# A change to a kernel

A Trainium2 kernel in raw Bass for eight cores. Each change is traced through the code before it is run; then its result is given, and at the end why.

## The inputs

The reference program's inputs, by name, type and shape, before any split over the cores:

~~~text
L0_attn_u: float32 [8, 1024, 512]
L0_attn_in_w: float32 [512, 1536]
L0_attn_in_b: float32 [1536]
L0_attn_short_w: float32 [1536, 3]
L0_attn_short_b: float32 [1536]
L0_attn_mlp_w1: float32 [3, 64]
L0_attn_mlp_b1: float32 [64]
L0_attn_mlp_w2: float32 [64, 64]
L0_attn_mlp_b2: float32 [64]
L0_attn_mlp_w3: float32 [64, 64]
L0_attn_mlp_b3: float32 [64]
L0_attn_mlp_wo: float32 [64, 512]
L0_attn_freq: float32 [1, 64]
L0_attn_filt_bias: float32 [512]
L0_attn_out_w: float32 [512, 512]
L0_attn_out_b: float32 [512]
L0_ffn_router_w: float32 [16, 512]
L0_ffn_router_b: float32 [16]
L0_ffn_w1: float32 [2048, 512]
L0_ffn_b1: float32 [2048]
L0_ffn_w2: float32 [512, 2048]
L0_ffn_b2: float32 [512]
~~~

## The kernel

This version passes the check below. Parts that the changes do not touch are left out, as marked.

~~~python
from contextlib import ExitStack
import numpy as np
import concourse.bass as bass
from concourse import mybir
F32 = mybir.dt.float32
F16 = mybir.dt.float16
ALU = mybir.AluOpType
ACT = mybir.ActivationFunctionType
AX_X = mybir.AxisListType.X
P = 128
NCORES, L, D = 8, 1024, 512
NI, FILT = 3 * D, 64
KD = D // P
NG = D // P
NJ = NI // P
NT = L // P
HF = 512
NCH, NTT = L // HF, HF // P
HID, NE, TOPK = 2048, 16, 4
EPS = 1e-5
NHALF, W = 2, D // 2
GH = NG // NHALF
# ... lines 23 to 28 stand in the diff
SW, SK, SV, SY = 64.0, 64.0, 64.0, 64.0
ORDER = (8, 4, 9, 5, 10, 6, 11, 7, 0, 1, 2, 3)
def build(nc, a, out):
    ctx = ExitStack()
    with ctx:
        def sb(name, offset, shape, dt):
            return nc.alloc_sbuf_tensor_at(name, shape, dt, offset=offset)
        def sem(name):
            return ctx.enter_context(nc.semaphore(name))
        def wait(eng, s, n):
            if n > 0:
                eng.wait_ge(s, n)
        K = 1024
        XS = 384
        XT = XS + 16 * K
        INW = XT + 16 * K
        R56 = INW + 24 * K
        FM = R56 + 24 * K + 64
        IM = FM + 12800
        KH = IM + 12800
        X0 = KH + 34 * K
        KS = X0 + 16 * K
        VX = KS + 16 * K
        Z32 = VX + 16 * K
        ZHL = Z32 + 16 * K
        END = ZHL + 16 * K
        assert END <= 224 * K
        x_sb = sb("x_sb", XS, [P, NT, D], F32)
        xt_hi, xt_lo = (sb(n, XT + 8 * K * i, [P, KD, L], F16) for i, n in enumerate(("xt_hi", "xt_lo")))
        inw_hi, inw_lo = (sb(n, INW + 12 * K * i, [P, KD, NI], F16) for i, n in enumerate(("inw_hi", "inw_lo")))
# ... lines 59 to 66 stand in the diff
        x0 = sb("x0", X0, [P, NG, L], F32)
        ks = sb("ks", KS, [P, NHALF, NT, W], F32)
        xs = sb("xs", KS, [P, NHALF, NT, W], F32)
        xn = [sb(f"xn{i}", VX + 2 * K * i, [P, D], F32) for i in range(4)]
        vx = sb("vx", VX, [P, NG, L], F32)
        f_a, f_n, f_r, f_h = (sb(n, Z32 + 2 * K * i, [P, HF], F32) for i, n in enumerate(("f_a", "f_n", "f_r", "f_h")))
        zt_w1 = sb("zt_w1", ZHL, [3, L + FILT], F32)
        zt, fw1 = zt_w1[:, 0:L], zt_w1[:, L:L + FILT]
# ... lines 75 to 91 stand in the diff
        yconv = sb("yconv", R56 + 8 * K, [P, NT, GH, P], F32)
        g_at = (FM, XT)
        g_hi = [sb(f"g_hi{h}", g_at[h], [P, GH, L], F16) for h in range(NHALF)]
        g_lo = [sb(f"g_lo{h}", g_at[h] + 4 * K, [P, GH, L], F16) for h in range(NHALF)]
        wst = [sb(f"wst{i}", at, [P, 1024], F32) for i, at in enumerate(
            (XT + 8 * K, XT + 12 * K, FM + 8 * K, IM + 4 * K, KH + 8 * K, KH + 12 * K))]
        w1_hi, w1_lo = (sb(n, INW + 16 * K * i, [P, KD, HID], F16) for i, n in enumerate(("w1_hi", "w1_lo")))
        ow_hi, ow_lo = (sb(n, R56 + 16 * K + 4 * K * i, [P, KD, D], F16) for i, n in enumerate(("ow_hi", "ow_lo")))
        w2_hi, w2_lo = (sb(n, KH + 16 * K * i, [P, NE, D], F16) for i, n in enumerate(("w2_hi", "w2_lo")))
        xres = sb("xres", ZHL, [P, NT, D], F32)
        ht_hi = [sb(f"ht_hi{m}", X0 + 8 * K * m, [P, KD, HF], F16) for m in range(NCH)]
        ht_lo = [sb(f"ht_lo{m}", X0 + 8 * K * m + 4 * K, [P, KD, HF], F16) for m in range(NCH)]
        NHB = 4
        hid_hi = [sb(f"hid_hi{i}", KS + 2 * K * i, [P, HF], F16) for i in range(NHB)]
        hid_lo = [sb(f"hid_lo{i}", KS + 2 * K * i + K, [P, HF], F16) for i in range(NHB)]
        xn2 = [sb(f"xn2_{i}", KS + 8 * K + 2 * K * i, [P, D], F32) for i in range(2)]
# ... lines 108 to 133 left out
        ps = ctx.enter_context(nc.psum_tensor("ps", [P, 8 * HF], F32))
# ... lines 135 to 138 left out
        x_in = [sem(f"x_in{t}") for t in range(NT)]
        const_in, filt_in, decay_in, fwd_in, inv_in = (sem(n) for n in ("const_in", "filt_in", "decay_in", "fwd_in",
                                                                      "inv_in"))
        inw_in = [sem(f"inw_in{k}") for k in range(KD)]
        eps_d, pad0, tabs = sem("eps_d"), sem("pad0"), sem("tabs")
        st_d, ag_d, sd_d, rs_d, nm_d, xn_d, go = (sem(n) for n in ("st_d", "ag_d", "sd_d", "rs_d", "nm_d", "xn_d", "go"))
        xt_t, xt_h, xt_l = sem("xt_t"), sem("xt_h"), sem("xt_l")
        sw_set = sem("sw_set")
        inw_s, inw_h, inw_l = sem("inw_s"), sem("inw_h"), sem("inw_l")
        f_mm, f_dve, f_sin, k_mm, k_tap, k_fb = (sem(n) for n in ("f_mm", "f_dve", "f_sin", "k_mm", "k_tap", "k_fb"))
# ... lines 149 to 157 stand in the diff
        w_h, w_l = sem("w_h"), sem("w_l")
        b1_in, b1_s, sm_in, rw_h, rw_l, w_s = (sem(n) for n in ("b1_in", "b1_s", "sm_in", "rw_h", "rw_l", "w_s"))
        xr_in = [sem(f"xr_in{t}") for t in range(NT)]
        ob_in, xr_b, xr_b2 = sem("ob_in"), sem("xr_b"), sem("xr_b2")
        op_mm, x1_d, st2, ag2, sd2, rs2, xn_2 = (sem(n) for n in ("op_mm", "x1_d", "st2", "ag2", "sd2", "rs2", "xn_2"))
        ht_t, ht_h, ht_l = sem("ht_t"), sem("ht_h"), sem("ht_l")
        ro_mm, ro_ev, tk, pk_d = (sem(n) for n in ("ro_mm", "ro_ev", "tk", "pk_d"))
        f1, f2, h_r, h_h, h_l, o_d, o_st = (sem(n) for n in ("f1", "f2", "h_r", "h_h", "h_l", "o_d", "o_st"))
        ND, NP_ = 13, 8
        NDI, NPI = 21, 9
        ODD_SUMS = (0, 2, 4, 6, 8, 12)
        X_BANK = (0, 1, 2, 3, 0, 1, 7, 6)
# ... lines 170 to 197 left out
        def wait_piece_room(eng, i):
# ... lines 199 to 203 left out
            if i == OW_N + 1:
                eng.wait_ge(pt_d, NHALF * NPAIR)
# ... lines 206 to 210 left out
        B_RO, B_XT, B_HID, B_ACC = (7, 2), 2, (0, 1, 3), 4
        OP_BANK, FIRST_XT = (0, 1, 6, 7, 4, 5, 2, 3), (0, 1, 6, 7)
        def tile_at(what, e):
            t, rest = divmod(e - PLAN[what], 2)
# ... lines 215 to 217 left out
        def _(sp):
            for t in range(NT):
                sp.dma_start(x_sb[:, t, :], a["x"][t * P:(t + 1) * P, :]).then_inc(x_in[t], 16)
# ... lines 221 to 228 stand in the diff
                if i == OW_N:
                    sp.wait_ge(up_mm, NJ)
                if i == OW_N + 2:
                    sp.wait_ge(fw_mm, 4 * NPAIR)
                if i == OW_N + 3:
                    sp.wait_ge(iv_mm, 2 * NG)
                if i >= OW_N + NST:
# ... lines 236 to 243 stand in the diff
            for t in range(NT):
                sp.dma_start(xres[:, t, :], a["x"][t * P:(t + 1) * P, :]).then_inc(xr_in[t], 16)
            for dst, name in ((out_b, "out_b"), (b2, "b2")):
                sp.dma_start(dst[:, :], a[name].partition_broadcast(P)).then_inc(ob_in, 16)
            load_piece(OW_N + 3)
            sp.wait_ge(ib_d, 2 * NDI)
            sp.wait_ge(ib_p, 2 * NPI)
            sp.dma_start(rw_f[:, :, :], a["rwt"].rearrange("(k p) n -> p k n", p=P)).then_inc(sm_in, 16)
            sp.dma_start(rb[:, :], a["rb"].partition_broadcast(P)).then_inc(sm_in, 16)
            sp.dma_start(restart[:, :], a["restart"].partition_broadcast(P)).then_inc(sm_in, 16)
            for i in range(OW_N + NST, NW):
                load_piece(i)
            for n in range(NT):
                m, t = divmod(n, NTT)
                sp.wait_ge(o_d, (m * NE + NE - 1) * NTT + t + 1)
                sp.dma_start(out[n * P:(n + 1) * P, :], xres[:, n, :]).then_inc(o_st, 16)
            sp.wait_ge(o_st, 16 * NT)
        @block.tensor
        def _(pe):
            mm = nc.tensor.matmul
            def mm3(o, s, m, start, stop):
                mm(o, s[0], m[0], start=start, stop=False)
                mm(o, s[0], m[1], start=False, stop=False)
                return mm(o, s[1], m[0], start=False, stop=stop)
            def filter_layer(n):
                if n:
                    pe.wait_ge(f_sin, n)
                for c in range(2):
                    cs = slice(FILT * c, FILT * (c + 1))
                    if n == 0:
                        last = mm(bank(6)[cs, :], fw1[:, :], zt[:, c * HF:(c + 1) * HF], start=True, stop=True)
                    else:
                        last = mm(bank(6)[cs, :], (fw2, fw3)[n - 1][cs, :], f_h[cs, :], start=True, stop=True)
                last.then_inc(f_mm, 1)
            def transpose_x(t):
# ... lines 279 to 284 left out
                for k in range(KD):
                    last = nc.tensor.transpose(bank(X_BANK[t])[:, k * P:(k + 1) * P], xn[t % 4][:, k * P:(k + 1) * P],
                                               ident[:, :])
                last.then_inc(xt_t, 1)
            def project_part(s, k, halves=range(2)):
                j, b = ORDER[s], up_bank(s)
                js = slice(j * P, (j + 1) * P)
                for c in halves:
                    cs = slice(c * HF, (c + 1) * HF)
                    last = mm3(bank(b + c), (inw_hi[:, k, js], inw_lo[:, k, js]), (xt_hi[:, k, cs], xt_lo[:, k, cs]),
                               k == 0, k == KD - 1)
                if k == KD - 1 and 1 in halves:
                    last.then_inc(up_mm, 1)
            def project(s):
                if s == NJ - 1:
                    pe.wait_ge(pt_d, 2 * NPAIR - 1)
                else:
                    wait(pe, up_ev, s - 1)
                for k in range(KD):
                    project_part(s, k)
            def taps(j):
                pe.wait_ge(xt_l, min(j + 5, NT))
                wait(pe, k_tap, j - 3)
                c, q = divmod(j, NT // 2)
                cs = slice(FILT * c, FILT * (c + 1))
                mm(bank(TAP_BANK[j % 4]), f_h[cs, q * P:(q + 1) * P], fwo[cs, :], start=True, stop=True).then_inc(k_mm, 1)
            def transpose_vx(h, r):
                pe.wait_ge(vx_p, GH * (h + 1))
                if h == 0:
                    pe.wait_ge(k_ev, 3 + r)
                else:
                    pe.wait_ge(k_ev, 7 + r)
                for j in range(4):
                    for g in range(GH):
                        at = pair_bank(r) * HF + j * W + g * P
                        last = nc.tensor.transpose(ps[:, at:at + P],
# ... lines 321 to 356 stand in the diff
                b = 2 + 2 * (i % 2)
                cs = slice(gi * P, (gi + 1) * P)
                for k in range(4):
                    pos = 4 * c + k
# ... lines 361 to 369 stand in the diff
            pe.wait_ge(const_in, 16)
            for t in range(4):
                transpose_x(t)
# ... lines 373 to 386 left out
            for s in range(2):
                for k in range(KD):
                    pe.wait_ge(inw_h, k + 1)
                    pe.wait_ge(inw_l, k + 1)
# ... lines 391 to 397 stand in the diff
            for r in range(2):
                transpose_vx(0, r)
            for s in range(5, 8):
                project(s)
            for n in range(NPAIR, 2 * NPAIR):
# ... lines 403 to 408 left out
            for n in range(2 * NPAIR + 2, 3 * NPAIR):
                forward(n)
            project(9)
            for n in range(3 * NPAIR, 3 * NPAIR + 2):
                forward(n)
# ... lines 414 to 420 stand in the diff
            project(NJ - 1)
            for i in range(5, 8):
                inverse(i)
            def out_high(n, g):
                h, gi = divmod(g, GH)
                high = g_hi[h][:, gi, n * P:(n + 1) * P]
                mm(bank(OP_BANK[n]), high, ow_hi[:, g, :], start=g == 0, stop=False)
                mm(bank(OP_BANK[n]), high, ow_lo[:, g, :], start=False, stop=False)
            def out_low(n, g):
                h, gi = divmod(g, GH)
                last = mm(bank(OP_BANK[n]), g_lo[h][:, gi, n * P:(n + 1) * P], ow_hi[:, g, :],
                          start=False, stop=g == NG - 1)
                if g == NG - 1:
                    last.then_inc(op_mm, 1)
            def transpose_h(m, t, b):
                n = m * NTT + t
                pe.wait_ge(xn_2, n + 1)
                if b == B_XT:
                    wait(pe, ht_h, n)
                    wait(pe, ht_l, n)
# ... lines 441 to 443 left out
                for k in range(KD):
                    last = nc.tensor.transpose(bank(b)[:, k * P:(k + 1) * P], xn2[t % 2][:, k * P:(k + 1) * P],
                                               ident[:, :])
                last.then_inc(ht_t, 1)
            def route(m):
                pe.wait_ge(ht_h, (m + 1) * NTT)
                pe.wait_ge(ht_l, (m + 1) * NTT)
                for t in range(NTT):
                    ts = slice(t * P, (t + 1) * P)
                    for k in range(KD):
                        last = mm3(bank(B_RO[m])[:, t * NE:(t + 1) * NE], (ht_hi[m][:, k, ts], ht_lo[m][:, k, ts]),
                                   (rw_hi[:, k, :], rw_lo[:, k, :]), k == 0, k == KD - 1)
                last.then_inc(ro_mm, 1)
            def mlp_in(n, first=0, end=NTT):
                m, e = divmod(n, NE)
                es, ts = slice(e * P, (e + 1) * P), slice(first * P, end * P)
                wait(pe, h_r, n - 2)
# ... lines 461 to 467 left out
                for k in range(KD):
                    last = mm3(bank(B_HID[n % 3])[:, ts], (w1_hi[:, k, es], w1_lo[:, k, es]),
                               (ht_hi[m][:, k, ts], ht_lo[m][:, k, ts]), k == 0, k == KD - 1)
                if end == NTT:
                    last.then_inc(f1, 1)
# ... lines 473 to 536 left out
        def _(act):
            fn = nc.scalar.activation
# ... lines 539 to 542 left out
            def norm_x(t):
                act.wait_ge(nm_d, t // 4 + 1)
                wait(act, xt_t, t - 3)
# ... lines 546 to 551 left out
            def sine(n):
                act.wait_ge(f_dve, 6 * n + 6)
                fn(f_h[:, :], f_r[:, :], ACT.Sin).then_inc(f_sin, 1)
            def split_inw(k):
                act.wait_ge(inw_s, k + 1)
                fn(inw_hi[:, k, :], inw_f[:, k, :], ACT.Copy).then_inc(inw_h, 1)
            def evacuate(s):
                j = ORDER[s]
                src = bank(up_bank(s), 2)
                act.wait_ge(up_mm, s + 1)
                if s < NJ - 1:
                    if s >= 4:
                        act.wait_ge(cv_2, s - 3 if s < 6 else s - 1)
                    fn(up_of(s)[:, :], src, ACT.Identity, bias=in_b[:, j:j + 1], scale=1.0 / SW)
                else:
                    act.wait_ge(up_mm, NJ)
                    for k in range(2):
                        fn(up_last[k][:, :], src, ACT.Identity, bias=tap_bias[k][:, j:j + 1],
                           scale=tap_scale[k][:, j:j + 1])
                g = j % NG
                if j < NG:
                    act.wait_ge(k_tap, NT)
                    if g == NG // 2:
                        act.wait_ge(py_d, 2)
                    acc = x0[:, g, :]
                else:
                    wait(act, vx_p, g - 1)
                    acc = (acc_x1, acc_v)[j // NG - 1][g % 2][:, :]
                fn(acc, src, ACT.Identity, bias=t1_bias[:, j:j + 1], scale=t1_scale[:, j:j + 1]).then_inc(up_ev, 1)
            def take_vx(h, r):
                act.wait_ge(vx_t, 2 * h + r + 1)
                act.wait_ge(bf_d, ND * (h + 1))
# ... lines 584 to 618 stand in the diff
                h, gi = divmod(g, GH)
                act.wait_ge(g_d, g + 1)
                act.wait_ge(fw_mm, 4 * NPAIR)
                if h:
                    act.wait_ge(cv_2, NJ)
                fn(g_hi[h][:, gi, :].rearrange("p (j q) -> p j q", j=NT), yconv[:, :, gi, :], ACT.Copy).then_inc(g_h, 1)
            def split_w(i):
                wait_piece_room(act, i)
                at, turn = place(i)
                act.wait_ge(w_in[at], 16 * turn)
                fn(staged(i), staged(i), ACT.Copy, scale=SW).then_inc(w_s, 1)
                act.wait_ge(w_s, i + 1)
                fn(piece_parts(i)[0], staged(i), ACT.Copy).then_inc(w_h, 1)
# ... lines 632 to 654 left out
            for k in range(2, KD):
                split_inw(k)
            act.wait_ge(tabs, 8)
# ... lines 658 to 703 stand in the diff
            for i in range(5, 7):
                take_iv(i)
            split_g(0)
            take_iv(7)
# ... lines 708 to 716 left out
            def hidden(n):
                act.wait_ge(f1, n + 1)
                wait(act, h_l, n - 1)
                fn(relu[n % 2][:, :], bank(B_HID[n % 3]), ACT.Relu, bias=b1[:, n % NE:n % NE + 1]).then_inc(h_r, 1)
                act.wait_ge(h_r, n + 1)
                wait(act, f2, (n - NHB + 1) * NTT)
                fn(hid_hi[n % NHB][:, :], relu[n % 2][:, :], ACT.Copy).then_inc(h_h, 1)
            act.wait_ge(sm_in, 16 * 3)
            fn(rw_hi[:, :, :], rw_f[:, :, :], ACT.Copy, scale=SW).then_inc(rw_h, 1)
# ... lines 726 to 750 left out
        def _(dve):
            v = nc.vector
            tt, stt = v.tensor_tensor, v.scalar_tensor_tensor
# ... lines 754 to 785 left out
            def filter_layer(n):
# ... lines 787 to 791 left out
                v.tensor_scalar(f_n[:, :], f_n[:, :], ROUND, None, ALU.subtract).then_inc(f_dve, 1)
                dve.wait_ge(f_dve, 6 * n + 3)
                wait(dve, f_sin, n)
                stt(f_r[:, :], f_n[:, :], -TWO_PI_HI, f_a[:, :], ALU.mult, ALU.add).then_inc(f_dve, 1)
                dve.wait_ge(f_dve, 6 * n + 4)
                stt(f_r[:, :], f_n[:, :], -TWO_PI_LO, f_r[:, :], ALU.mult, ALU.add).then_inc(f_dve, 1)
# ... lines 798 to 804 left out
            def short_conv(s):
                j = ORDER[s]
                g = j % NG
                acc = x0[:, g, :] if j < NG else (acc_x1, acc_v)[j // NG - 1][g % 2][:, :]
                dve.wait_ge(up_ev, s + 1)
                stt(acc[:, 1:], up_of(s)[:, 0:L - 1], short_w[:, 3 * j + 1:3 * j + 2], acc[:, 1:], ALU.mult, ALU.add) \
                    .then_inc(cv_1, 1)
                dve.wait_ge(cv_1, s + 1)
                stt(acc[:, 2:], up_of(s)[:, 0:L - 2], short_w[:, 3 * j:3 * j + 1], acc[:, 2:], ALU.mult, ALU.add) \
                    .then_inc(cv_2, 1)
            def take_taps(j):
                dve.wait_ge(k_mm, j + 1)
                tt(ks[:, :, j, :], bank(TAP_BANK[j % 4]).rearrange("p (h c) -> p h c", h=NHALF),
                   decay[:, j, :].rearrange("p (h c) -> p h c", h=NHALF), ALU.mult).then_inc(k_tap, 1)
            def butterfly(tr, between=None):
                at = ND * tr
# ... lines 821 to 824 left out
                odd = t_m[:, 0:6, :].rearrange("p (r s) w -> p s r w", r=2)[:, 1:3, :, :]
                ends = t_m[:, 6:10, :].rearrange("p (r s) w -> p s r w", r=2)
                at_2, at_6 = FREQ.index(2), FREQ.index(6)
                f73 = slice(FREQ.index(7), FREQ.index(1), -2)
                def done(inst):
                    inst.then_inc(bf_d, 1)
                if tr == 0:
                    dve.wait_ge(k_fb, 2)
                elif tr >= 2:
                    dve.wait_ge(xs_ev, 2 * (tr - 1))
                done(tt(m13, x[:, 1:4, :], x[:, 7:4:-1, :], ALU.subtract))
                done(tt(n13, x[:, 1:4, :], x[:, 7:4:-1, :], ALU.add))
                dve.wait_ge(bf_d, at + 2)
                done(stt(plus, m2n2, C2, x[:, 0:5:4, :], ALU.mult, ALU.add))
                done(stt(minus, m2n2, -C2, x[:, 0:5:4, :], ALU.mult, ALU.add))
                dve.wait_ge(bf_d, at + 4)
                done(stt(m2n2, m3n1, TAN, m1n3, ALU.mult, ALU.add))
# ... lines 842 to 874 stand in the diff
                dve.wait_ge(fw_mm, n + 1)
                if i == 0:
                    dve.wait_ge(k_ev, 2 * NPAIR)
                    dve.wait_ge(kn_d, 4)
                    dve.wait_ge(vx_t, 2)
                if i == 3:
                    dve.wait_ge(vx_t, 4)
                wait(dve, py_d, i - 1)
                for k in range(2):
                    spec = spec_k[:, 2 * p:2 * p + 2, k:k + 1, hs].to_broadcast([P, 2, 2, W])
                    last = tt(prod(i)[k][:, :, :, :], x, spec, ALU.mult)
                    last.then_inc(pt_1, 1)
                dve.wait_ge(pt_1, 2 * i + 2)
                if p == 0:
                    last = tt(prod(i)[0][0:1, 0, 1, :], x[0:1, 0, 1, :], nyq_k[0:1, hs], ALU.mult)
# ... lines 890 to 900 stand in the diff
            filter_layer(0)
            stats_x(1)
            filter_layer(1)
# ... lines 904 to 910 left out
            for j in range(NT):
# ... lines 912 to 928 left out
                if j == 5:
                    dve.wait_ge(tabs, 4)
                    taps_w = short_w.rearrange("p (j k) -> p k j", k=3)
                    for k, shift in enumerate((1, 0)):
                        v.tensor_scalar(tap_scale[k][:, :], taps_w[:, shift, :], 1.0 / SW, None, ALU.mult).then_inc(tabs, 1)
                        tt(tap_bias[k][:, :], in_b, taps_w[:, shift, :], ALU.mult).then_inc(tabs, 1)
# ... lines 935 to 945 stand in the diff
            nyquist(0)
# ... lines 947 to 973 stand in the diff
                dve.wait_ge(cv_2, NJ - NG + g + 1)
                y = yconv[:, :, gi, :]
                stt(y, y, SY / L, x0[:, g, :].rearrange("p (j q) -> p j q", j=NT), ALU.mult, ALU.mult).then_inc(g_d, 1)
            def split_g(g):
                h, gi = divmod(g, GH)
                dve.wait_ge(g_h, g + 1)
                g_parts = [v[h][:, gi, :].rearrange("p (j q) -> p j q", j=NT) for v in (g_lo, g_hi)]
                tt(g_parts[0], yconv[:, :, gi, :], g_parts[1], ALU.subtract) \
                    .then_inc(g_l, 1)
            def inverse_butterfly(h):
                at, base = NDI * h, NPI * h
# ... lines 985 to 993 left out
                def done(inst):
                    inst.then_inc(ib_d, 1)
                C_, D_, PV, UQ, W1_, W3_, E0 = 0, 1, 2, 4, 6, 7, 8
                S17, D17, S35, D35, A, B = ODD_SUMS
                d17s35, d35s17 = slice(D17, S35 + 2, 3), slice(D35, S17, -5)
                dve.wait_ge(iv_ev, 4 * (h + 1))
                if h == 0:
# ... lines 1001 to 1009 stand in the diff
                dve.wait_ge(ib_d, at + 4)
                done(tt(e(slice(E0, E0 + 4, 3)), e(slice(C_, C_ + 2)), x[:, FREQ.index(4), :, :], ALU.add))
                done(tt(e(slice(E0 + 1, E0 + 3)), e(slice(C_, C_ + 2)), x[:, FREQ.index(4), :, :], ALU.subtract))
                done(tt(e(W1_), e(UQ), e(PV + 1), ALU.subtract))
                done(tt(e(W3_), e(UQ), e(PV + 1), ALU.add))
                dve.wait_ge(ib_p, base + 4)
                done(stt(o(slice(A + 1, B + 1, 3)), o(d35s17), TAN, o(d17s35), ALU.mult, ALU.add))
                done(stt(o(slice(A + 3, B + 3, 3)), o(d17s35), -TAN, o(d35s17), ALU.mult, ALU.add))
                dve.wait_ge(ib_d, at + 8)
                wait(dve, g_l, GH * h)
                wait(dve, g_h, GH * h)
# ... lines 1021 to 1024 left out
                dve.wait_ge(ib_d, at + 10)
                dve.wait_ge(ib_p, base + NPI - 1)
                done(tt(o(slice(3, 6)), o(slice(A + 1, A + 4)), o(slice(B, B + 3)), ALU.add))
                dve.wait_ge(ib_d, at + 15)
# ... lines 1029 to 1042 left out
            def residual(m, t, b):
# ... lines 1044 to 1047 left out
                stt(x1, bank(b), 1.0 / (SY * SW), x1, ALU.mult, ALU.add).then_inc(x1_d, 1)
# ... lines 1049 to 1051 left out
            def norm_h(m, t):
                n = m * NTT + t
                wait(dve, ht_t, n - 1)
                v.tensor_scalar(xn2[t % 2][:, :], xres[:, n, :], mv2[:, 2 * n:2 * n + 1], rs2_t[:, n:n + 1],
                                ALU.subtract, ALU.mult).then_inc(xn_2, 1)
# ... lines 1057 to 1061 left out
            def top4(m):
                def by_tile(x):
                    return x[:, :].rearrange("p (t e) -> p t e", t=NTT)
                at = 6 * m
# ... lines 1066 to 1069 left out
                for t in range(NTT):
                    last = v.max(top8[:, 8 * t:8 * t + 8], lg[:, t * NE:(t + 1) * NE])
# ... lines 1072 to 1154 left out
        def _(pool):
            g_ = nc.gpsimd
            tt, stt = g_.tensor_tensor, g_.scalar_tensor_tensor
            def product(g):
# ... lines 1159 to 1161 left out
                tt(vx[:, g, :], acc_v[g % 2][:, :], acc_x1[g % 2][:, :], ALU.mult).then_inc(vx_p, 1)
            def butterfly(tr):
                at = NP_ * tr
                x = (ks, ks, xs, xs)[tr][:, tr % 2, :, :]
                A, B = t_ab[:, 0:4, :], t_ab[:, 4:8, :]
                def done(inst):
                    inst.then_inc(bf_p, 1)
                if tr == 0:
# ... lines 1170 to 1172 left out
                elif tr >= 2:
                    pool.wait_ge(xs_ev, 2 * (tr - 1))
                wait(pool, bf_d, ND * tr)
# ... lines 1176 to 1187 stand in the diff
                acc = x0[:, NG - 1, :]
                pool.wait_ge(up_ev, NJ)
# ... lines 1190 to 1208 stand in the diff
                S17, D17, S35, D35, A, B = ODD_SUMS
                def o(n):
                    return o_t[:, n, :]
                def done(inst):
                    inst.then_inc(ib_p, 1)
                pool.wait_ge(iv_ev, 4 * (h + 1))
                if h:
                    pool.wait_ge(ib_d, NDI * h)
                f1_, f3_, f5_, f7_ = (x[:, FREQ.index(f), :, :] for f in (1, 3, 5, 7))
                done(tt(o_t[:, S17:S17 + 2, :], f1_, f7_, ALU.add))
                done(tt(o_t[:, D17:D17 + 2, :], f1_, f7_, ALU.subtract))
                done(tt(o_t[:, S35:S35 + 2, :], f3_, f5_, ALU.add))
                done(tt(o_t[:, D35:D35 + 2, :], f3_, f5_, ALU.subtract))
                pool.wait_ge(ib_p, at + 4)
                done(tt(o(A), o(S17), o(S35), ALU.add))
                done(tt(o(A + 2), o(S17), o(S35), ALU.subtract))
                done(tt(o(B + 1), o(D17 + 1), o(D35 + 1), ALU.add))
                done(tt(o(B + 3), o(D17 + 1), o(D35 + 1), ALU.subtract))
                pool.wait_ge(ib_p, at + NPI - 1)
                pool.wait_ge(ib_d, NDI * h + 10)
                done(tt(o(slice(0, 3)), o(slice(A + 1, A + 4)), o(slice(B, B + 3)), ALU.subtract))
            def split_w(i):
                pool.wait_ge(w_h, i + 1)
                hi, lo = piece_parts(i)
                tt(lo, staged(i), hi, ALU.subtract).then_inc(w_l, 1)
# ... lines 1234 to 1238 left out
            def split_inw(k):
                pool.wait_ge(inw_h, k + 1)
                tt(inw_lo[:, k, :], inw_f[:, k, :], inw_hi[:, k, :], ALU.subtract).then_inc(inw_l, 1)
            for k in range(KD - 1):
                scale_inw(k)
            for k in range(2):
                split_inw(k)
            scale_inw(KD - 1)
# ... lines 1247 to 1265 stand in the diff
            last_conv()
            odd_inverse(1)
            for i in range(1, OW_N):
# ... lines 1269 to 1294 left out
def layouts(x):
# ... lines 1296 to 1300 left out
    return {
# ... lines 1302 to 1311 left out
        "rb": np.concatenate([x["L0_ffn_router_b"]] * NTT),
        "w1t": x["L0_ffn_w1"].T,
        "b1": cols(x["L0_ffn_b1"], NE),
# ... lines 1315 to 1323 stand in the diff
    p = np.arange(P // 2)
    a0 = 2 * np.pi * np.outer(q, 16 * p) / 2048
    a8 = 2 * np.pi * np.outer(q, 8 + 16 * p) / 2048
    none = np.zeros((P, P // 2))
    s0 = -np.sin(a0)
    s0[:, 0] = np.cos(np.pi * q)
    fwd += [np.hstack([np.cos(a0), none]), np.hstack([none, np.cos(a8)]), np.hstack([s0, none]),
            np.hstack([none, -np.sin(a8)])]
    c0, n0 = np.cos(a0).T.copy(), -np.sin(a0).T
    c0[0] *= 0.5
    n0[0] = 0.5 * np.cos(np.pi * q)
    none = none.T
    inv += [np.vstack([c0, none]), np.vstack([none, np.cos(a8).T]), np.vstack([n0, none]), np.vstack([none, -np.sin(a8).T])]
    for f in FREQ[1:]:
        ang = 2 * np.pi * np.outer(q, f + 16 * np.arange(P)) / 2048
        c, s = np.cos(ang), np.sin(ang)
        fwd += [c, -s, -c]
        inv += [-s.T, c.T, s.T]
    return [np.stack(m, axis=1) for m in (fwd, inv)]
def position_features():
    f = np.float32
    t = np.linspace(0.0, 1.0, L, dtype=f)
    w = (f(2.0 * np.pi) * np.linspace(0.0, L - 1.0, L, dtype=f) / f(L)).astype(f)
    angle = f(0.0001) * w
    return np.stack([t, np.cos(angle), -np.sin(angle)]).astype(f)
def constants():
    f = np.float32
# ... lines 1351 to 1361 stand in the diff
    nc = bass.Bass("TRN2", target_bir_lowering=False, dynamic_dma_scratch_size=256)
    given = {k: np.asarray(v) for k, v in inputs.items()}
    x = given["L0_attn_u"]
# ... lines 1365 to 1372 left out
~~~

## The check

Each version is built for the chip and then run in the instruction-level simulator with its race detector on. The run must end, and the outputs must be finite and agree with the reference within bounds. A version can fail by a data race, a semaphore race, a deadlock, NaN or inf, wrong values, a read of memory that it has not written, or a refusal by the build. The simulator fills memory that was never written with NaN and refuses most reads of bytes that still belong to an earlier tile.

## Change 1, to the kernel above

~~~diff
--- before.py
+++ after.py
@@ -23,6 +23,7 @@
 NPOS = 8
 NPAIR = NPOS // 2
 FREQ = (0, 2, 4, 6, 1, 3, 5, 7)
+PAIRS = (2, 3, 0, 1)
 NMAT = 4 + 3 * (NPOS - 1)
 C1, C2, C3 = (float(np.cos(np.pi * k / 8)) for k in (1, 2, 3))
 TAN = C3 / C1
@@ -59,8 +60,8 @@
         inw_f = sb("inw_f", R56, [P, KD, NI], F32)
         acc_v = [sb(f"acc_v{i}", R56 + 4 * K * i, [P, L], F32) for i in range(2)]
         acc_x1 = [sb(f"acc_x1{i}", R56 + 8 * K + 4 * K * i, [P, L], F32) for i in range(2)]
-        fwd_hi, fwd_lo = (sb(n, FM + 6400 * i, [P, NMAT, P], F16) for i, n in enumerate(("fwd_hi", "fwd_lo")))
-        inv_hi, inv_lo = (sb(n, IM + 6400 * i, [P, NMAT, P], F16) for i, n in enumerate(("inv_hi", "inv_lo")))
+        fwd = sb("fwd", FM, [P, NMAT, P], F32)
+        inv = sb("inv", IM, [P, NMAT, P], F32)
         spec_k = sb("spec_k", KH, [P, NPOS, 2, D], F32)
         nyq_k = sb("nyq_k", KH + 32 * K, [P, D], F32)
         decay = sb("decay", X0, [P, NT, D], F32)
@@ -75,17 +76,13 @@
         fw = sb("fw", ZHL + 5 * K, [P, 2 * FILT + D], F32)
         fw2, fw3, fwo = fw[:, 0:FILT], fw[:, FILT:2 * FILT], fw[:, 2 * FILT:2 * FILT + D]
         filtb = sb("filtb", ZHL + 8 * K, [1, D], F32)
-        z32 = sb("z32", Z32, [P, NPOS, 2, W], F32)
-        z_hi, z_lo = (sb(n, ZHL + 8 * K * i, [P, NPOS, 2, W], F16) for i, n in enumerate(("z_hi", "z_lo")))
+        z = [sb(f"z{i}", (Z32, ZHL)[i], [P, NPOS, 2, W], F32) for i in range(2)]
         t_ab = sb("t_ab", XS, [P, 8, W], F32)
         t_c = sb("t_c", XS + 8 * K, [P, 2, W], F32)
         t_m = sb("t_m", IM, [P, 10, W], F32)
         prod_even, prod_odd, prod_1 = ([sb(f"{n}_{k}", at + 4 * K * k, [P, 2, 2, W], F32) for k in range(2)]
                                        for n, at in (("prod_even", VX), ("prod_odd", VX + 8 * K), ("prod_1", X0 + 8 * K)))
-        y32 = [sb(f"y32_{i}", KS + 4 * K * i, [P, 2, 2, W], F32) for i in range(2)]
-        y_at = (R56, ZHL)
-        yh = [sb(f"yh{h}", y_at[h], [P, NPOS, 2, W], F16) for h in range(NHALF)]
-        yl = [sb(f"yl{h}", y_at[h] + 8 * K, [P, NPOS, 2, W], F16) for h in range(NHALF)]
+        y = [sb(f"y{h}", (R56, ZHL)[h], [P, NPOS, 2, W], F32) for h in range(NHALF)]
         iv = [sb(f"iv{h}", (Z32, KS)[h], [P, NPOS, 2, GH, P], F32) for h in range(NHALF)]
         e_t = sb("e_t", XS, [P, 12, W], F32)
         o_t = sb("o_t", VX, [P, 16, W], F32)
@@ -149,9 +146,8 @@
         up_mm, up_ev, cv_1, cv_2, vx_p, vx_t, xs_ev = (sem(n) for n in ("up_mm", "up_ev", "cv_1", "cv_2", "vx_p", "vx_t",
                                                                       "xs_ev"))
         bf_d, bf_p = sem("bf_d"), sem("bf_p")
-        z_he, z_ho, z_le, z_lo_ = (sem(n) for n in ("z_he", "z_ho", "z_le", "z_lo_"))
         fw_mm, k_ev, kn_d = sem("fw_mm"), sem("k_ev"), sem("kn_d")
-        pt_1, pt_d, py_d, y_h, y_l = (sem(n) for n in ("pt_1", "pt_d", "py_d", "y_h", "y_l"))
+        pt_1, pt_d, py_d = (sem(n) for n in ("pt_1", "pt_d", "py_d"))
         iv_mm, iv_ev, ib_d, ib_p = (sem(n) for n in ("iv_mm", "iv_ev", "ib_d", "ib_p"))
         g_d, g_h, g_l = sem("g_d"), sem("g_h"), sem("g_l")
         w_in = [sem(f"w_in{i}") for i in range(NST + OW_N)]
@@ -221,8 +217,7 @@
             for k in range(KD):
                 sp.dma_start(inw_f[:, k, :], a["in_w"][k * P:(k + 1) * P, :]).then_inc(inw_in[k], 16)
             sp.dma_start(decay[:, :, :], a["decay"].rearrange("(j p) c -> p j c", p=P)).then_inc(decay_in, 16)
-            sp.dma_start(fwd_hi[:, :, :], a["fwd_hi"]).then_inc(fwd_in, 16)
-            sp.dma_start(fwd_lo[:, :, :], a["fwd_lo"]).then_inc(fwd_in, 16)
+            sp.dma_start(fwd[:, :, :], a["fwd"]).then_inc(fwd_in, 16)
             def load_piece(i):
                 if i == 0:
                     sp.wait_ge(pt_d, NPAIR + 2)
@@ -236,8 +231,7 @@
                     sp.wait_ge(w_l, i - NST + 1)
                 sp.dma_start(staged(i), piece_source(i)).then_inc(w_in[place(i)[0]], 16)
             sp.wait_ge(bf_d, 4 * ND)
-            sp.dma_start(inv_hi[:, :, :], a["inv_hi"]).then_inc(inv_in, 16)
-            sp.dma_start(inv_lo[:, :, :], a["inv_lo"]).then_inc(inv_in, 16)
+            sp.dma_start(inv[:, :, :], a["inv"]).then_inc(inv_in, 16)
             for i in range(OW_N + 3):
                 load_piece(i)
             sp.wait_ge(iv_mm, 2 * NG)
@@ -321,36 +315,35 @@
                                                    vx[:, GH * h + g, (4 * r + j) * P:(4 * r + j + 1) * P], ident[:, :])
                 last.then_inc(vx_t, 1)
             def forward(n):
-                tr, p = divmod(n, NPAIR)
+                tr, at_pair = divmod(n, NPAIR)
+                p = PAIRS[at_pair]
                 if n == 0:
                     pe.wait_ge(k_tap, NT)
                 if n < 2 * NPAIR + 2:
                     wait(pe, k_ev, n - 1)
                 else:
                     pe.wait_ge(pt_d, n - 2 * NPAIR - 1)
-                if tr == 1 and p < 2:
-                    pe.wait_ge(xs_ev, 1 + p)
-                if tr == 2 and p < 2:
-                    pe.wait_ge(xs_ev, 3 + p)
+                if tr == 1 and at_pair < 2:
+                    pe.wait_ge(xs_ev, 1 + at_pair)
+                if tr == 2 and at_pair < 2:
+                    pe.wait_ge(xs_ev, 3 + at_pair)
                 if p < 2:
-                    pe.wait_ge(z_he, tr + 1)
-                    pe.wait_ge(z_le, tr + 1)
+                    pe.wait_ge(bf_d, ND * (tr + 1))
+                    pe.wait_ge(bf_p, NP_ * (tr + 1))
                 else:
-                    pe.wait_ge(z_ho, tr + 1)
-                    pe.wait_ge(z_lo_, tr + 1)
+                    pe.wait_ge(bf_d, ND * (tr + 1) - 3)
                 for i in range(2):
                     pos = 2 * p + i
                     for ri in range(2):
                         o = bank(pair_bank(n) + i)[:, ri * W:(ri + 1) * W]
                         for src in range(2):
                             at = ((0, 1), (2, 3))[ri][src] if pos == 0 else 1 + 3 * pos + ((0, 1), (1, 2))[ri][src]
-                            last = mm3(o, (fwd_hi[:, at, :], fwd_lo[:, at, :]),
-                                       (z_hi[:, pos, src, :], z_lo[:, pos, src, :]), src == 0, src == 1)
+                            last = mm(o, fwd[:, at, :], z[tr % 2][:, pos, src, :], start=src == 0, stop=src == 1)
                 last.then_inc(fw_mm, 1)
             def inverse(i):
-                h, c, gi = i // 4, i // 2 % 2, i % 2
-                pe.wait_ge(y_l, NPAIR * h + 2 * c + 2)
-                pe.wait_ge(y_h, NPAIR * h + 2 * c + 2)
+                h, turn, gi = i // 4, i // 2 % 2, i % 2
+                c = PAIRS[2 * turn] // 2
+                pe.wait_ge(py_d, NPAIR * h + 2 * turn + 2)
                 wait(pe, iv_ev, i - 1)
                 if i == 0:
                     pe.wait_ge(up_ev, NJ - 1)
@@ -361,9 +354,8 @@
                     o = ps[:, b * HF + k * 2 * P:b * HF + (k + 1) * 2 * P]
                     for src in range(2):
                         at = 2 * src if pos == 0 else 1 + 3 * pos + 1 - src
-                        last = mm3(o, (yh[h][:, pos, src, cs], yl[h][:, pos, src, cs]),
-                                   [v[:, at:at + 2, :].rearrange("p a n -> p (a n)") for v in (inv_hi, inv_lo)],
-                                   src == 0, src == 1)
+                        last = mm(o, y[h][:, pos, src, cs], inv[:, at:at + 2, :].rearrange("p a n -> p (a n)"),
+                                  start=src == 0, stop=src == 1)
                 last.then_inc(iv_mm, 1)
             pe.wait_ge(filt_in, 16 * 3)
             filter_layer(0)
@@ -391,7 +383,7 @@
                     project_part(s, k, range(1, 2) if k < 2 else range(2))
             for s in range(2, 4):
                 project(s)
-            pe.wait_ge(fwd_in, 32)
+            pe.wait_ge(fwd_in, 16)
             for n in range(NPAIR):
                 forward(n)
             project(4)
@@ -414,7 +406,7 @@
             project(10)
             for n in range(3 * NPAIR + 2, 4 * NPAIR):
                 forward(n)
-            pe.wait_ge(inv_in, 32)
+            pe.wait_ge(inv_in, 16)
             inverse(0)
             for i in range(1, 5):
                 inverse(i)
@@ -584,35 +576,17 @@
                 act.wait_ge(bf_p, NP_ * (h + 1))
                 fn(xs[:, h, 4 * r:4 * r + 4, :], bank(pair_bank(r), 2).rearrange("p (j c) -> p j c", j=4), ACT.Copy) \
                     .then_inc(xs_ev, 1)
-            def split_z(tr, odd):
-                act.wait_ge(bf_d, ND * tr + (ND - 3 if odd else ND))
-                wait(act, fw_mm, NPAIR * (tr - 1) + 2 + 2 * odd if tr else 0)
-                ps_ = slice(4 * odd, 4 * odd + 4)
-                fn(z_hi[:, ps_, :, :], z32[:, ps_, :, :], ACT.Copy).then_inc((z_he, z_ho)[odd], 1)
             def take_k(n):
-                h, p = divmod(n, NPAIR)
+                h, p = n // NPAIR, PAIRS[n % NPAIR]
                 act.wait_ge(fw_mm, n + 1)
                 if n == NPAIR - 1:
                     act.wait_ge(cv_2, 4)
                 fn(spec_k[:, 2 * p:2 * p + 2, :, h * W:(h + 1) * W],
                    bank(pair_bank(n), 2).rearrange("p (i k c) -> p i k c", i=2, k=2), ACT.Copy, scale=1.0 / (SK * SV)) \
                     .then_inc(k_ev, 1)
-            def split_y(i):
-                h, p = divmod(i, NPAIR)
-                act.wait_ge(py_d, i + 1)
-                if i == 0:
-                    act.wait_ge(vx_p, NG)
-                if h:
-                    act.wait_ge(fw_mm, 3 * NPAIR + p + 1)
-                fn(yh[h][:, 2 * p:2 * p + 2, :, :], y32[i % 2][:, :, :, :], ACT.Copy).then_inc(y_h, 1)
             def take_iv(i):
-                h, c, gi = i // 4, i // 2 % 2, i % 2
+                h, c, gi = i // 4, PAIRS[2 * (i // 2 % 2)] // 2, i % 2
                 act.wait_ge(iv_mm, i + 1)
-                if h == 0:
-                    act.wait_ge(z_le, 4)
-                    act.wait_ge(z_lo_, 4)
-                else:
-                    act.wait_ge(y_l, 2 * NPAIR)
                 fn(iv[h][:, 4 * c:4 * c + 4, :, gi, :], bank(2 + 2 * (i % 2), 2).rearrange("p (f k q) -> p f k q", f=4, k=2),
                    ACT.Copy).then_inc(iv_ev, 1)
             def split_g(g):
@@ -658,46 +632,24 @@
             act.wait_ge(inw_l, KD)
             for s in range(2):
                 evacuate(s)
-            split_z(0, 1)
-            split_z(0, 0)
             for s in range(2, 4):
                 evacuate(s)
             for n in range(NPAIR):
                 take_k(n)
-            split_z(1, 0)
-            split_z(1, 1)
             for r in range(2):
                 take_vx(0, r)
             for s in range(4, 6):
                 evacuate(s)
             for s in range(6, 8):
                 evacuate(s)
-            take_k(NPAIR)
-            take_k(NPAIR + 1)
-            split_z(2, 0)
-            take_k(NPAIR + 2)
-            take_k(NPAIR + 3)
-            split_z(2, 1)
+            for n in range(NPAIR, 2 * NPAIR):
+                take_k(n)
             for r in range(2):
                 take_vx(1, r)
-            evacuate(8)
-            split_y(0)
-            split_z(3, 0)
-            split_y(1)
-            split_z(3, 1)
-            evacuate(9)
-            split_y(2)
-            split_y(3)
-            evacuate(10)
-            split_y(4)
-            take_iv(0)
-            split_y(5)
-            take_iv(1)
-            split_y(6)
-            take_iv(2)
-            take_iv(3)
-            split_y(7)
-            take_iv(4)
+            for s in range(8, 11):
+                evacuate(s)
+            for i in range(5):
+                take_iv(i)
             for i in range(OW_N):
                 split_w(i)
             evacuate(11)
@@ -842,33 +794,27 @@
                 dve.wait_ge(bf_d, at + 5)
                 done(stt(m3n3, m1n3, -TAN, m3n1, ALU.mult, ALU.add))
                 dve.wait_ge(bf_d, at + 6)
-                wait(dve, z_lo_, tr)
+                wait(dve, fw_mm, NPAIR * (tr - 1) if tr > 1 else 0)
+                zt_ = z[tr % 2]
                 for i, f in enumerate((1, 5)):
-                    done(stt(z32[:, FREQ.index(f), :, :], odd[:, i, :, :], C1, ends[:, i, :, :], ALU.mult, ALU.add))
-                done(stt(z32[:, f73, 0, :], odd[:, :, 0, :], -C1, ends[:, :, 0, :], ALU.mult, ALU.add))
-                done(stt(z32[:, f73, 1, :], odd[:, :, 1, :], C1, ends[:, :, 1, :], ALU.mult, ALU.subtract))
+                    done(stt(zt_[:, FREQ.index(f), :, :], odd[:, i, :, :], C1, ends[:, i, :, :], ALU.mult, ALU.add))
+                done(stt(zt_[:, f73, 0, :], odd[:, :, 0, :], -C1, ends[:, :, 0, :], ALU.mult, ALU.add))
+                done(stt(zt_[:, f73, 1, :], odd[:, :, 1, :], C1, ends[:, :, 1, :], ALU.mult, ALU.subtract))
                 if between is not None:
                     between()
                 dve.wait_ge(bf_p, NP_ * (tr + 1))
-                wait(dve, z_le, tr)
                 A, B = t_ab[:, 0:4, :], t_ab[:, 4:8, :]
-                done(stt(z32[:, at_2, :, :], A[:, 0:2, :], C2, B[:, 0:3:2, :], ALU.mult, ALU.add))
-                done(stt(z32[:, at_6, 0, :], A[:, 0, :], -C2, B[:, 0, :], ALU.mult, ALU.add))
-                done(stt(z32[:, at_6, 1, :], A[:, 1, :], C2, B[:, 2, :], ALU.mult, ALU.subtract))
-            def split_z(tr, odd):
-                dve.wait_ge((z_he, z_ho)[odd], tr + 1)
-                wait(dve, fw_mm, NPAIR * (tr - 1) + 2 + 2 * odd if tr else 0)
-                ps_ = slice(4 * odd, 4 * odd + 4)
-                tt(z_lo[:, ps_, :, :], z32[:, ps_, :, :], z_hi[:, ps_, :, :], ALU.subtract) \
-                    .then_inc((z_le, z_lo_)[odd], 1)
+                done(stt(zt_[:, at_2, :, :], A[:, 0:2, :], C2, B[:, 0:3:2, :], ALU.mult, ALU.add))
+                done(stt(zt_[:, at_6, 0, :], A[:, 0, :], -C2, B[:, 0, :], ALU.mult, ALU.add))
+                done(stt(zt_[:, at_6, 1, :], A[:, 1, :], C2, B[:, 2, :], ALU.mult, ALU.subtract))
             def nyquist(h):
                 hs = slice(h * W, (h + 1) * W)
-                dve.wait_ge(k_ev, NPAIR * h + 1)
+                dve.wait_ge(k_ev, NPAIR * h + PAIRS.index(0) + 1)
                 v.tensor_copy(nyq_k[0:1, hs], spec_k[0:1, 0, 1, hs]).then_inc(kn_d, 1)
                 dve.wait_ge(kn_d, 2 * h + 1)
                 v.memset(spec_k[0:1, 0, 1, hs], 0.0).then_inc(kn_d, 1)
             def multiply(i):
-                h, p = divmod(i, NPAIR)
+                h, p = i // NPAIR, PAIRS[i % NPAIR]
                 n = 2 * NPAIR + i
                 x = bank(pair_bank(n), 2).rearrange("p (i k c) -> p i k c", i=2, k=2)
                 hs = slice(h * W, (h + 1) * W)
@@ -890,11 +836,6 @@
                     last.then_inc(pt_d, 1)
                 else:
                     dve.sem_inc(pt_d, 1)
-            def split_y(i):
-                h, p = divmod(i, NPAIR)
-                dve.wait_ge(y_h, i + 1)
-                ps_ = slice(2 * p, 2 * p + 2)
-                tt(yl[h][:, ps_, :, :], y32[i % 2][:, :, :, :], yh[h][:, ps_, :, :], ALU.subtract).then_inc(y_l, 1)
             dve.wait_ge(const_in, 16)
             stats_x(0)
             root_x(0)
@@ -935,11 +876,9 @@
             dve.wait_ge(k_tap, NT)
             butterfly(0, between=lambda: short_conv(0))
             short_conv(1)
-            split_z(0, 0)
             short_conv(2)
             short_conv(3)
             butterfly(1)
-            split_z(1, 0)
             short_conv(4)
             dve.wait_ge(b1_in, 16)
             v.tensor_scalar(b1[:, :], b1[:, :], SW, None, ALU.mult).then_inc(b1_s, 1)
@@ -947,27 +886,12 @@
             butterfly(2, between=lambda: short_conv(5))
             short_conv(6)
             short_conv(7)
-            split_z(2, 0)
             nyquist(1)
-            split_z(2, 1)
             butterfly(3, between=lambda: (multiply(0), multiply(1)))
-            multiply(2)
-            split_y(0)
-            split_z(3, 0)
-            multiply(3)
-            split_y(1)
-            short_conv(8)
-            multiply(4)
-            split_y(2)
-            multiply(5)
-            split_y(3)
-            short_conv(9)
-            multiply(6)
-            split_y(4)
-            multiply(7)
-            split_y(5)
-            short_conv(10)
-            split_y(6)
+            for i in range(2, 2 * NPAIR):
+                multiply(i)
+                if i in (3, 5, 7):
+                    short_conv(8 + (i - 3) // 2)
             def gate(g):
                 h, gi = divmod(g, GH)
                 dve.wait_ge(ib_d, NDI * (h + 1))
@@ -1001,9 +925,7 @@
                     dve.wait_ge(bf_p, 4 * NP_)
                 done(tt(e(C_), z(0, 0), z(0, 1), ALU.add))
                 done(tt(e(D_), z(0, 0), z(0, 1), ALU.subtract))
-                if h == 0:
-                    split_y(2 * NPAIR - 1)
-                else:
+                if h:
                     split_g(GH * h - 1)
                 done(tt(e(slice(PV, PV + 2)), x[:, FREQ.index(2), :, :], x[:, FREQ.index(6), :, :], ALU.add))
                 done(tt(e(slice(UQ, UQ + 2)), x[:, FREQ.index(2), :, :], x[:, FREQ.index(6), :, :], ALU.subtract))
@@ -1176,12 +1098,13 @@
                 done(tt(A, x[:, 0:4, :], x[:, 4:8, :], ALU.add))
                 done(tt(B, x[:, 0:4, :], x[:, 4:8, :], ALU.subtract))
                 pool.wait_ge(bf_p, at + 1)
-                wait(pool, z_le, tr)
+                wait(pool, fw_mm, NPAIR * (tr - 1) if tr > 1 else 0)
+                zt_ = z[tr % 2]
                 done(tt(t_c[:, :, :], A[:, 0:2, :], A[:, 2:4, :], ALU.add))
-                done(tt(z32[:, FREQ.index(4), :, :], A[:, 0:2, :], A[:, 2:4, :], ALU.subtract))
+                done(tt(zt_[:, FREQ.index(4), :, :], A[:, 0:2, :], A[:, 2:4, :], ALU.subtract))
                 pool.wait_ge(bf_p, at + 4)
-                done(tt(z32[:, 0, 0, :], t_c[:, 0, :], t_c[:, 1, :], ALU.add))
-                done(tt(z32[:, 0, 1, :], t_c[:, 0, :], t_c[:, 1, :], ALU.subtract))
+                done(tt(zt_[:, 0, 0, :], t_c[:, 0, :], t_c[:, 1, :], ALU.add))
+                done(tt(zt_[:, 0, 1, :], t_c[:, 0, :], t_c[:, 1, :], ALU.subtract))
                 done(tt(A[:, 0, :], B[:, 1, :], B[:, 3, :], ALU.subtract))
                 done(tt(A[:, 1, :], B[:, 1, :], B[:, 3, :], ALU.add))
             def last_conv():
@@ -1190,19 +1113,15 @@
                 tt(acc[:, 1:], acc[:, 1:], up_last[0][:, 0:L - 1], ALU.add).then_inc(cv_1, 1)
                 pool.wait_ge(cv_1, NJ)
                 tt(acc[:, 2:], acc[:, 2:], up_last[1][:, 0:L - 2], ALU.add).then_inc(cv_2, 1)
-            def split_z(tr):
-                pool.wait_ge(z_ho, tr + 1)
-                wait(pool, fw_mm, NPAIR * tr if tr else 0)
-                tt(z_lo[:, 4:8, :, :], z32[:, 4:8, :, :], z_hi[:, 4:8, :, :], ALU.subtract).then_inc(z_lo_, 1)
             def combine(i):
                 kr, ki = prod(i)
+                h, p = i // NPAIR, PAIRS[i % NPAIR]
                 pool.wait_ge(pt_d, i + 1)
                 if i == 0:
-                    pool.wait_ge(bf_d, 3 * ND)
-                wait(pool, y_l, i - 1)
-                y = y32[i % 2]
-                tt(y[:, :, 0, :], kr[:, :, 0, :], ki[:, :, 1, :], ALU.subtract)
-                tt(y[:, :, 1, :], kr[:, :, 1, :], ki[:, :, 0, :], ALU.add).then_inc(py_d, 1)
+                    pool.wait_ge(vx_p, NG)
+                to = y[h][:, 2 * p:2 * p + 2, :, :]
+                tt(to[:, :, 0, :], kr[:, :, 0, :], ki[:, :, 1, :], ALU.subtract)
+                tt(to[:, :, 1, :], kr[:, :, 1, :], ki[:, :, 0, :], ALU.add).then_inc(py_d, 1)
             def odd_inverse(h):
                 at = NPI * h
                 x = iv[h][:, :, :, :, :].rearrange("p f k g q -> p f k (g q)")
@@ -1247,19 +1166,14 @@
             for k in range(2, KD):
                 split_inw(k)
             butterfly(0)
-            split_z(0)
             product(0)
             butterfly(1)
             product(1)
-            split_z(1)
             butterfly(2)
             product(2)
             product(3)
             butterfly(3)
-            combine(0)
-            combine(1)
-            split_z(3)
-            for i in range(2, 2 * NPAIR):
+            for i in range(2 * NPAIR):
                 combine(i)
             odd_inverse(0)
             split_w(0)
@@ -1315,9 +1229,6 @@
         "w2t": x["L0_ffn_w2"].T,
         "b2": x["L0_ffn_b2"],
     }
-def parts(m):
-    hi = m.astype(np.float16)
-    return hi, (m - hi.astype(np.float64)).astype(np.float16)
 def transform_matrices():
     q = np.arange(P)
     fwd, inv = [], []
@@ -1351,11 +1262,11 @@
     t = np.linspace(0.0, 1.0, L, dtype=f)
     deltas = np.linspace(np.log(0.01) / 1.5, np.log(0.01) / 0.3, D, dtype=f)
     decay = np.exp(-t[:, None] * np.abs(deltas)[None, :])
-    fwd, inv = (parts(m) for m in transform_matrices())
+    fwd, inv = (m.astype(f) for m in transform_matrices())
     return {
         "decay": (decay * f(SK)).astype(f),
         "restart": np.tile((np.arange(NE) > 0).astype(f), NTT),
-        "fwd_hi": fwd[0], "fwd_lo": fwd[1], "inv_hi": inv[0], "inv_lo": inv[1],
+        "fwd": fwd, "inv": inv,
     }
 def kernel(**inputs):
     from concourse.bass_utils import run_bass_kernel_spmd
~~~

### Trace

1. The hunks, in order.
- `PAIRS = (2, 3, 0, 1)` is new.
- `fwd` and `inv` become one F32 tile each, at FM and IM.
- `z[0]`, `z[1]` sit at Z32 and ZHL; `y[0]`, `y[1]` at R56 and ZHL; y32 at KS goes.
- Semaphores z_he, z_ho, z_le, z_lo_, y_h, y_l go.
- SP: one DMA per matrix tile.
- PE: `forward` and `inverse` use single F32 matmuls in PAIRS order; their input waits fall to 16.
- ACT: split_z and split_y go, `take_k` and `take_iv` map through PAIRS.
- DVE: butterflies write `z[tr % 2]`; nyquist and multiply are remapped; splits go.
- Pool: butterfly writes `z`, `combine` writes `y` directly.
- Host: F32 matrices named `fwd` and `inv`.

2. Sizes. NMAT = 4 + 3·7 = 25, so `fwd` takes 25·128·4 = 12800 bytes, exactly the FM span; `inv` likewise. `z[i]` is 8·2·256·4 = 16 KiB, and so is `y[h]`. Every tile fits its old region.

3. Are the F32 matmuls legal? Stationary operands are 128 columns, moving 256 columns, output 256 fp32 in PSUM. In `forward`, ri = 0 finishes its two-source group before ri = 1 starts in the same bank. The Trainium skill's PSUM page says `first_mm` clears bits and not data over the bank, so the finished half survives. `inverse` finishes each k likewise. Filter layers already feed F32 to the PE. Legal.

4. Does `z[1]` at ZHL destroy filter constants still in use? Butterfly 1 on Pool waits for bf_d 13, and DVE reached that only after `dve.wait_ge(k_tap, NT)` and k_fb 2. The taps that read `fwo` were complete by then. Closed for the printed readers.

5. Reuse of z. Butterfly 2 waits `fw_mm` ≥ 4 before writing `z[0]`, and forwards 0..3 are its readers. Butterfly 3 waits for 8, covering forwards 4..7. Both DVE and Pool carry the wait.

6. Are z values complete when read? forward(0): p = 2, positions 4 and 5, waits bf_d 10. The seven tracked increments preceding the odd writes, 4 + 1 + 1 plus the later order, need a count: waits inside reach `at + 6`, then i = 0, 1 and two f73 writes bring it to 10. The odd half is therefore complete. The even half waits bf_d 13 and bf_p 8, both butterfly ends.

7. `y[1]` over `z[1]`. combine(4) writes positions 4, 5 after pt_d 5; multiply(4) waited fw_mm 13, so forward(12), with p = 2, had read exactly those positions. combine(7) writes positions 2, 3 after fw_mm 16. The index order is the same on both sides, so the overlay is ordered.
   `y[0]` lies over acc_v and acc_x1: combine(0) waits vx_p 4, and product is their reader. yconv and y[0] overlap, but inverse_butterfly(0) waits iv_ev 4, after inverses 0..3.

8. iv writes. iv[0] at Z32 is written after iv_mm 1, and PE issues inverse(0) after all of its forwards. The tensor page states that MATMULs complete in program order, so z[0] is no longer being read. iv[1] at KS lies over xs; inverse(4) follows forward(15), which waited bf_d 52 and bf_p 32.

9. Could the new order deadlock? ACT issues evacuate 0..3, take_k 0..3, take_vx(0, ·), evacuate 4..7, take_k 4..7, take_vx(1, ·), evacuate 8..10, take_iv 0..4. DVE reaches multiply(0) inside butterfly 3 after bf_d 49, which frees the odd forwards 12 and 13 of that transform; multiply(0) itself needs fw_mm 9 from transform 2. forward(10) waits pt_d 1. evacuate(10) waits cv_2 9, given by short_conv(8) after multiply(3), and py_d 2 from combine(1). Neither needs evacuate(10). No cycle appears in the printed lines; PE lines 403-408 are left out.

10. nyquist(h) waits k_ev 4h + 3. take_k(2) has p = PAIRS[2] = 0, so position 0 is ready. The pairing of multiply, combine, inverse (c = 1, then 0) and take_iv also agrees, with py_d 2 covering positions 4..7.

11. take_k keeps `if n == NPAIR - 1: act.wait_ge(cv_2, 4)`. Was that wait tied to the trip or to the destination? Before, n = 3 wrote `spec_k[:, 6:8]`, which is KH + 24 KiB to KH + 32 KiB. Now PAIRS[3] = 1, so the waiting trip writes KH + 8 to 16 KiB, while n = 1 has p = 3 and writes KH + 24 to 32 KiB with no cv_2 wait.
   What does cv_2 protect? It counts short_conv's last reads of `up_of(s)`. From `act.wait_ge(cv_2, s - 3 if s < 6 else s - 1)`: s = 4 waits for conv 0, s = 5 for conv 1, then s = 6 for conv 4 and s = 7 for conv 5. So four up buffers serve s = 0..3, while later trips cycle through two. The buffers of s = 2 and 3 are never reused as up buffers: 2 · 4 KiB = 8 KiB, exactly the size of positions 6 and 7. cv_2 4 means conv 2 and conv 3 are done. The address of up_of is left out, but take_k's only other operands are its PSUM banks, already ordered by fw_mm.

12. Does another chain order take_k(1) after short_conv(3)? take_k(1) waits fw_mm 2. forward(1), p = 3, waits bf_d 10 and no useful k_ev, and stands behind forward(0)'s wait for k_tap 8. DVE signals bf_d 10 before even short_conv(0), which runs as `between`. PE's project(2) and project(3) wait on up_ev only. On ACT, evacuate(3) comes earlier, but it writes up and does not wait for DVE to read it. Nothing brings cv_2 3 or 4 into that chain. take_k(1) may therefore write over the up rows that short_conv(2) and short_conv(3) read on DVE. The overview page says engines run in parallel and synchronise only through semaphores. This one stays open.

13. Remaining places. inv's DMA waits bf_d 52, after the last t_m read. fwd_in and inv_in receive 16 each and are awaited at 16. g_hi[0] at FM waits fw_mm 16. Names `z` and `y` resolve to build's lists in the printed functions; the local `z(0, 0)` of inverse_butterfly is defined in left-out lines.

14. Weighing. Spaces, z and y reuse, and liveness close. The guard on spec_k positions 6 and 7 stayed with trip 3 while the write moved to trip 1. The overlap with up buffers 2 and 3 is inferred from the retained guard and the buffer count. A race between ACT's write and DVE's reads is the forecast; wrong values are only a timing-dependent consequence.

Verdict before the run: it fails with a data race (chance of passing: 14 in 100).

### Result

The version failed with a data race.

~~~text
RaceCondition: Single-core race (core 0)
WRITE(spec_k_55) without proper synchronization with prior op READ(up2_162) which is DVE instruction #90, but this WRITE is only synchronized with DVE instructions through #82.
Prior Instruction I-2892 : DVE TensorScalarPtr out=[dt.float32@acc_v1_50_set+1:[[1024, 128], [1, 1023]]] in=[dt.float32@up2_162_set:[[1024, 128], [1, 1023]], dt.float32@consts_131_set+168:[[192, 128], [1, 1]], dt.float32@acc_v1_50_set+1:[[1024, 128], [1, 1023]]] op0=AluOpType.mult reverse0=False op1=AluOpType.add reverse1=False apply_transpose=False is_tensor_scalar_addr=False is_scalar_tensor_tensor=True is_tensor_tensor_scan=False negate_second_output=False  update:S[cv_1]++1
Current Instruction I-2336 : ACT Activation out=[dt.float32@spec_k_55_set+6144:[[8192, 128], [512, 4], [1, 256]]] in=[dt.float32@ps_set+3072:[[4096, 128], [1, 1024]], 0, 0.000244140625, 0] func=ActivationFunctionType.Copy  update:S[k_ev]++1
~~~

## Trying a fix

Steps 11 and 12 found it: the ACT write at `spec_k` +6144 is `take_k(1)`, racing `short_conv(2)`, DVE #90, on `up2`. The cv_2 wait must follow pair 3. Likewise `load_piece(0)`'s pt_d 6 likely guards pair 1, under `wst4` and `wst5`, now needing pt_d 8.

~~~diff
--- before.py
+++ after.py
@@ -221,5 +221,5 @@
             def load_piece(i):
                 if i == 0:
-                    sp.wait_ge(pt_d, NPAIR + 2)
+                    sp.wait_ge(pt_d, NPAIR + PAIRS.index(1) + 1)
                 if i == OW_N:
                     sp.wait_ge(up_mm, NJ)
@@ -580,5 +580,5 @@
                 h, p = n // NPAIR, PAIRS[n % NPAIR]
                 act.wait_ge(fw_mm, n + 1)
-                if n == NPAIR - 1:
+                if n == PAIRS.index(NPAIR - 1):
                     act.wait_ge(cv_2, 4)
                 fn(spec_k[:, 2 * p:2 * p + 2, :, h * W:(h + 1) * W],
~~~

Trip 1 now waits for short_conv 2 and 3 before it writes positions 6 and 7; their inputs come from evacuations ACT issued earlier, so no cycle arises. The first weight piece waits for multiply(7), which needs no weight piece. Left-out placements and trip-bound waits are the remaining risk, as is an error bound under the F32 path, but the printed overlays close, so a pass is likely. Chance of passing: 80 in 100.

The patched version failed with a data race.

~~~text
RaceCondition: Single-core race (core 0)
WRITE(o_t_89) without proper synchronization with prior op READ(prod_even_0_78) which is Pool instruction #62, but this WRITE is only synchronized with Pool instructions through #61.
Prior Instruction I-3832 :  PL TensorTensor out=[dt.float32@y1_85_set:[[4096, 128], [512, 2], [1, 256]]] in=[dt.float32@prod_even_0_78_set:[[1024, 128], [512, 2], [1, 256]], dt.float32@prod_even_1_79_set+256:[[1024, 128], [512, 2], [1, 256]]] op=AluOpType.subtract 
Current Instruction I-3838 :  PL TensorTensor out=[dt.float32@o_t_89_set:[[4096, 128], [1, 512]]] in=[dt.float32@iv0_86_set+2048:[[4096, 128], [1, 512]], dt.float32@iv0_86_set+3584:[[4096, 128], [1, 512]]] op=AluOpType.add  update:S[ib_p]++1
~~~

### A second try, on top of the first

The first fault is gone and one that it hid shows. The prior instruction, Pool #62, is the subtraction of `combine(6)`, which reads `prod_even_0` and writes `y[1]`. The current one is the first addition of `odd_inverse(0)`. It writes `o_t` rows 0 and 1 at VX, over `prod_even_0`. It waits only for iv_ev 4, and the inverses behind that need py_d 4. multiply(7) waits for py_d 6, which brings Pool #61 into the chain, no later one. Before the change, ACT ran split_y(6), which waited for py_d 7, before `take_iv(3)`. Removing that split broke the link. A repair must wait for combine(6) and combine(7) before `o_t` is written. One Pool wait for py_d 8 covers both, and DVE's `o_t` writes inherit it through ib_p.

~~~diff
--- before.py
+++ after.py
@@ -1132,4 +1132,5 @@
                     inst.then_inc(ib_p, 1)
                 pool.wait_ge(iv_ev, 4 * (h + 1))
+                pool.wait_ge(py_d, 2 * NPAIR)
                 if h:
                     pool.wait_ge(ib_d, NDI * h)
~~~

All eight `combine` calls stand before `odd_inverse(0)` on Pool, and none needs its results, so the wait for 8 is reachable and adds no cycle. It covers the reads of both `prod_even` and `prod_odd` before `o_t` replaces them. The count stays at 8 for the second half. Another order that a removed split supplied may still be missing in left-out lines, and the values have not yet been compared, so some risk stays. Chance of passing: 77 in 100.

The patched version passed the check.

The pass bears out both race repairs; no chip ran it. The patch cures them, keeps the whole change and gives up the early load of piece 0. No run tested the `load_piece` hunk alone; it rests on the left-out `place`. False in try 1: "the printed overlays close"; VX did not. False in try 2: "must wait for combine(6) and combine(7)"; py_d 7 suffices, since `ib_p` orders rows 8 and up.

## Why change 1 failed

The deciding rule, from the Trainium skill's overview page, is that engines run in parallel and synchronise only through semaphores. In the passing kernel pair 3 was trip 3, so the guard `if n == NPAIR - 1:` covered the bytes that it was meant for. A chip could be harmed too: ACT can overwrite `up2` while DVE still needs it (not run).

The second fault has its own rule: when a removed instruction's wait is also part of a longer chain, whatever rests on that chain needs the order from elsewhere. The check does not take Pool's issue order alone for an order between a read and a later write. For a chip this second fault is not shown: both accesses are Pool instructions over the same 128 partitions, and by the Trainium skill's GPSIMD page each core finishes its share of one instruction before it starts the next, so the added `py_d` wait may only satisfy the check.

The trace in hindsight. The forecast was right. Step 11 decided it by asking whether the wait belonged to the trip or to the destination; step 12 showed that no other chain orders the two accesses. The message confirms the overlap that step 11 inferred, for `up2`; that the `up3` bytes overlap too is likely.

False: step 6, "seven tracked increments". Six precede the odd writes (2 + 2 + 1 + 1), and four more make 10.

False: step 13, that `y` resolves to `build`'s list in the printed functions. `gate` binds its own `y = yconv[:, :, gi, :]`; this does no harm.

False: step 14, "Spaces, z and y reuse, and liveness close", as far as it says that the spaces close. The second run showed `o_t` over the product tiles at VX unordered, an overlay that no step examined. `wst` at `KH + 8 * K` and `KH + 12 * K` also overlaps `spec_k` positions 2 and 3, which `multiply(7)` reads. A race there is likely; no run reported one, and the patched version makes `load_piece(0)` wait for that read.

To carry over. When a loop's order over destinations is permuted, check each wait guarded by the trip number: if it protects the bytes of one destination, it must come no later than the trip that now writes them, unless another chain gives the order. When a stage is removed, look for the orders that its waits supplied to others.
